# A change to a kernel

A Trainium2 kernel in Tile for eight cores. Each change is traced through the code before it is run; then its result is given, and at the end why.

## The inputs

From the reference program:

~~~python
kernel_name = 'mk_xattn_ffn_d1_seqx_r2_6a3d5d'
~~~

The reference program's inputs, by name, type and shape, before any split over the cores:

~~~text
x: bfloat16 [2, 2048, 512]
ctx_1024: bfloat16 [2, 128, 512]
L0_xattn_Wq: bfloat16 [512, 512]
L0_xattn_Wk: bfloat16 [512, 512]
L0_xattn_Wv: bfloat16 [512, 512]
L0_xattn_Wo: bfloat16 [512, 512]
L0_xattn_gq: bfloat16 [32]
L0_xattn_bq: bfloat16 [32]
L0_xattn_gk: bfloat16 [32]
L0_xattn_bk: bfloat16 [32]
L0_ffn_Win: bfloat16 [512, 64]
L0_ffn_bin_: bfloat16 [64]
L0_ffn_W1: bfloat16 [64, 16]
L0_ffn_b1: bfloat16 [64, 16]
L0_ffn_W2: bfloat16 [64, 16]
L0_ffn_b2: bfloat16 [64]
L0_ffn_Wout: bfloat16 [64, 512]
L0_ffn_bout: bfloat16 [512]
~~~

## The kernel

This version passes the check below.

~~~python
import concourse.bass as bass
import concourse.tile as tile
from concourse import mybir
from concourse.libnrt import PhysicalAddress
from concourse.replica_groups import get_dma_mask_from_physical, logical_to_physical_core_id
BF = mybir.dt.bfloat16
F32 = mybir.dt.float32
ACT = mybir.ActivationFunctionType
ALU = mybir.AluOpType
AX = mybir.AxisListType
ENG = mybir.EngineType
D = 512
H = 16
HD = 32
KV = 128
M = 64
NT = 4
EPS = 1e-5
SCALE = 1.0 / float(HD) ** 0.5
BOUND = 30.0
ORDER = (
    "cT cTe n10 consts na0 rl0 n11 rx0 k na1 ke n30 gp gpp g4 xT0 gc tm kc xTe0 gb q0 n12 n13 na2 na3 ksq kv "
    "tme qe0 fpp rl1 rx1 c0 fpe kln nm1 kex n32 n31 xT1 sq0 fpc xT2 xTe1 v0 xTe2 fpw ln0 q1 q2 ex0 n33 kn qe1 "
    "cb c1 qe2 qn0 ec kt xT3 kte sq1 xTe3 c2 sq2 v1 s0b s0a ln1 vv vx q3 e0a qe3 av0a ex1 v2 r0a e0b av0b ln2 "
    "ex2 o0a qn1 cs r0b s1b s1a c3 o0b e1a cse oT0 wi0 av1a oTe0 wo0 qn2 r1a o1a e1b av1b sq3 r1b v3 o1b s2b "
    "x2e0 bn0 ln3 s2a nT0 e2a nTe0 ba0 oT1 rsl0 oTe1 wi1 ex3 sg0 wo1 rsx0 e2b sb0 st0 fpool ste0 av2a bn1 h0 "
    "x2e1 ba1 nT1 nTe1 rsl1 qn3 rsx1 r2a s3b hh0 s3a o2a av2b sg1 g0 r2b sb1 o2b st1 gT0 fi0 f0 ste1 oT2 wi2 "
    "y0 h1 oTe2 hh1 wo2 bn2 e3b g1 e3a x2e2 ba2 fl gT1 av3a r3a av3b nT2 rsl2 nTe2 fi1 f1 rsx2 r3b y1 o3a sg2 "
    "o3b oT3a wi3 sb2 oTe3a oT3b st2 wo3a oTe3b ste2 wo3b x2e3b h2 hh2 x2e3a nT3b nT3a g2 nTe3b bn3 flp ba3 "
    "nTe3a fi2 gT2 flx rsl3 rsx3 sg3 f2 sb3 y2 fi3 st3 ste3 h3a h3b hh3a hh3b g3a g3b gT3 f3 y3a y3b"
).split()
ON_ACT = frozenset((
    "cTe ke xTe0 xTe2 xTe3 x2e0 ste0 x2e1 nTe1 sb1 gT0 y0 x2e2 gT1 nTe2 y1 oTe3a oTe3b x2e3b x2e3a nTe3b nTe3a "
    "sb3 y2 gT3 y3a"
).split())
ON_POOL = frozenset((
    "n32 n33 qn0 qn1 qn2 qn3"
).split())
HALVED = "3"
POST = "oT oTe wi wo x2e bn ba rsl rsx nT nTe sg sb st ste h hh g gT fi f y".split()
HEAT = {"": 4, "cT": 3}
def input_shard_spec():
    return {
        "x": ("core_a", ("core_b", "hbm"), None),
        "ctx_1024": ("core_a", None, None),
    }
def kernel(tc, ins, outs):
    nc = tc.nc
    out = outs[0]
    x = ins["x"]
    ctx = ins["ctx_1024"]
    xt_view = x[:, :, :].rearrange("b (p t) d -> p (b t) d", t=NT)
    out_view = out[:, :, :].rearrange("b (r p t) d -> p (b r) t d", t=NT, p=128)
    from contextlib import ExitStack
    with ExitStack() as es:
        const = es.enter_context(tc.tile_pool(name="const", bufs=1))
        work = es.enter_context(tc.tile_pool(name="work", bufs=NT))
        ps_s = es.enter_context(tc.tile_pool(name="ps_s", bufs=2, space=bass.MemoryType.PSUM))
        ps = es.enter_context(tc.tile_pool(name="ps", bufs=4, space=bass.MemoryType.PSUM))
        recvs = [const.tile([128, 8, NT, D], BF, name=f"recv{i}") for i in range(2)]
        ysends = [const.tile([128, NT, D], BF, name=f"ysend{i}") for i in range(2)]
        cc = es.enter_context(tc.collective(replica_groups=[list(range(8))], shared_outs=[r[:] for r in recvs],
                                         sems=4 * (NT + len(HALVED))))
        nc.scalar.preload_act_table_set("natural_log_exp_and_others")
        x_sb = const.tile([128, NT, D], BF, name="x_sb")
        c_sb = const.tile([128, D], BF, name="c_sb")
        wk = const.tile([128, 4, D], BF, name="wk")
        wq = const.tile([128, 4, D], BF, name="wq")
        wv = const.tile([128, 4, D], BF, name="wv")
        wo = const.tile([128, 4, D], BF, name="wo")
        win = const.tile([128, 4, M], BF, name="win")
        wout = const.tile([M + 1, D], BF, name="wout")
        gv = const.tile([HD, 3], BF, name="gv")
        fp = const.tile([M, 50], BF, name="fp")
        def wview(n):
            return ins[n][:, :].rearrange("(k p) n -> p k n", p=128)
        nc.sync.dma_start(c_sb[:], ctx[0, :, :])
        for t in range(2):
            nc.sync.dma_start(x_sb[:, t], xt_view[:, t])
        nc.sync.dma_start(wk[:], wview("L0_xattn_Wk"))
        for i, n in enumerate(("gq", "gk", "bq")):
            nc.sync.dma_start(gv[:, i:i + 1], ins["L0_xattn_" + n][:].unsqueeze(1))
        nc.sync.dma_start(wq[:], wview("L0_xattn_Wq"))
        for t in range(2, NT):
            nc.sync.dma_start(x_sb[:, t], xt_view[:, t])
        nc.sync.dma_start(wv[:], wview("L0_xattn_Wv"))
        nc.sync.dma_start(wo[:], wview("L0_xattn_Wo"))
        nc.sync.dma_start(win[:], wview("L0_ffn_Win"))
        nc.sync.dma_start(wout[0:M, :], ins["L0_ffn_Wout"][:, :])
        nc.sync.dma_start(wout[M:M + 1, :], ins["L0_ffn_bout"][:].unsqueeze(0))
        ident = const.tile([128, 128], BF, name="ident")
        blk = const.tile([128, 4, HD], BF, name="blk")
        dup = const.tile([M, 2, M], BF, name="dup")
        eye2 = const.tile([128, M], BF, name="eye2")
        mean = const.tile([128, 128], BF, name="mean")
        epst = const.tile([128, 1], F32, name="epst")
        gT4 = const.tile([M + 1, NT, 128], BF, name="gT4")
        nc.vector.memset(epst[:], EPS)
        nc.vector.memset(blk[:], 1.0 / HD)
        nc.vector.memset(mean[:], 1.0 / D)
        nc.vector.memset(gT4[M:M + 1, :, :], 1.0)
        with tc.manual_schedule(engines={ENG.Pool}):
            nc.gpsimd.memset(ident[:], 1.0)
            nc.gpsimd.affine_select(out=ident[:], in_=ident[:], pattern=[[-1, 128]], compare_op=ALU.is_equal,
                                    fill=0.0, base=0, channel_multiplier=1)
            nc.gpsimd.affine_select(out=blk[:], in_=blk[:], pattern=[[-HD, 4], [0, HD]], compare_op=ALU.is_ge,
                                    fill=0.0, base=0, channel_multiplier=1)
            nc.gpsimd.affine_select(out=blk[:], in_=blk[:], pattern=[[HD, 4], [0, HD]], compare_op=ALU.is_ge,
                                    fill=0.0, base=HD - 1, channel_multiplier=-1)
            nc.gpsimd.dma_start(fp[:, 0:16], ins["L0_ffn_W1"][:, :])
            nc.gpsimd.dma_start(fp[:, 16:32], ins["L0_ffn_b1"][:, :])
            nc.gpsimd.dma_start(fp[:, 32:48], ins["L0_ffn_W2"][:, :])
            nc.gpsimd.dma_start(fp[:, 48:49], ins["L0_ffn_bin_"][:].unsqueeze(1))
            nc.gpsimd.dma_start(fp[:, 49:50], ins["L0_ffn_b2"][:].unsqueeze(1))
            nc.gpsimd.tensor_copy(dup[:], ident[0:M, 0:M].unsqueeze(1).to_broadcast([M, 2, M]))
            nc.gpsimd.tensor_tensor(eye2[:], ident[:, 0:M], ident[:, M:2 * M], ALU.add)
        blk2 = blk[:].rearrange("p a b -> p (a b)")
        cen = const.tile([128, 128], BF, name="cen")
        zeros = const.tile([128, 512], BF, name="zeros")
        nc.vector.memset(zeros[:], 0.0)
        one = const.tile([HD, 1], BF, name="one")
        nc.vector.memset(one[:], 1.0)
        warm = ps_s.tile([128, 2, 4, 128], F32, name="warm", tag="s")
        def heat(n):
            for _ in range(n):
                nc.tensor.matmul(warm[:, 0].rearrange("p a b -> p (a b)"), zeros[:, 0:128], zeros[:],
                                 start=True, stop=True)
        rep = const.tile([HD, 4, HD], BF, name="rep")
        gp = const.tile([HD, 2], BF, name="gp")
        gsq = const.tile([HD, 2], F32, name="gsq")
        gfl = const.tile([HD, 2], BF, name="gfl")
        flag = const.tile([1, 1], mybir.dt.int32, name="flag")
        g4 = const.tile([128, 2], F32, name="g4")
        gc = const.tile([128, 128], BF, name="gc")
        tmat = const.tile([128, 128], BF, name="tmat")
        gbsel = const.tile([128, 4], BF, name="gbsel")
        cT = const.tile([128, 4, 128], BF, name="cT")
        kT = const.tile([128, 4, 128], BF, name="kT")
        kn = const.tile([128, 4, 128], BF, name="kn")
        kt = const.tile([128, 4, 128], BF, name="kt")
        ec = const.tile([128, H], F32, name="ec")
        vx = const.tile([128, H, HD + 1], BF, name="vx")
        pf = const.tile([128, 25], F32, name="pf")
        bb = const.tile([128, 8], F32, name="bb")
        w1e = const.tile([128, 8, 128], BF, name="w1e")
        nb1e = const.tile([128, 8, 128], BF, name="nb1e")
        w2sel = const.tile([128, 8, M], BF, name="w2sel")
        wb = const.tile([M, 16], F32, name="wb")
        gcon = const.tile([M, 1], F32, name="gcon")
        winc = const.tile([128, 4, M], BF, name="winc")
        mv1 = const.tile([128, NT, 2], F32, name="mv1")
        rs1 = const.tile([128, NT, 1], F32, name="rs1")
        nm1 = const.tile([128, NT, 1], F32, name="nm1")
        out_set = [0]
        P = {}
        S = {}
        def psum(n, shape, dt=F32):
            P[n] = ps.tile(shape, dt, name="p_" + n, tag="m")
            return P[n]
        def sbuf(n, t, shape, dt=BF):
            S[n + t] = work.tile(shape, dt, name=n)
            return S[n + t]
        def evac(n, dst, src):
            if n in ON_ACT:
                nc.scalar.copy(dst, src)
            else:
                nc.vector.tensor_copy(dst, src)
        def transposes(n, en, src, ks):
            mm = en in ON_ACT
            p = psum(n, [128, len(ks), 128], F32 if mm else BF)
            for z, k in enumerate(ks):
                blk_k = src[:, k * 128:(k + 1) * 128]
                if mm:
                    nc.tensor.matmul(p[:, z, :], blk_k, ident[:], start=True, stop=True)
                else:
                    nc.tensor.transpose(p[:, z, :], blk_k, ident[:])
        def proj_T(n, w, rhsT):
            p = psum(n, [128, 4, 128])
            for dt in range(4):
                for k in range(4):
                    nc.tensor.matmul(p[:, dt, :], w[:, k, dt * 128:(dt + 1) * 128], rhsT[:, k, :],
                                     start=(k == 0), stop=(k == 3))
        def rsqrt_eps(dst, tmp, var):
            nc.scalar.activation(tmp, var, ACT.Ln, bias=epst[0:var.shape[0], 0:1])
            nc.scalar.activation(dst, tmp, ACT.Exp, scale=-0.5)
        def consts():
            nc.vector.tensor_tensor(cen[:], ident[:], blk2, ALU.subtract)
            nc.vector.tensor_copy(rep[:], ident[0:HD, 0:HD].unsqueeze(1).to_broadcast([HD, 4, HD]))
        def gp_():
            nc.vector.tensor_tensor(gp[:, 0:1], gv[:, 0:1], gv[:, 1:2], ALU.mult)
            nc.vector.tensor_tensor(gp[:, 1:2], gv[:, 2:3], gv[:, 1:2], ALU.mult)
        def fl():
            nc.gpsimd.tensor_tensor(gsq[:], gp[:], gp[:], ALU.mult)
            nc.gpsimd.tensor_scalar(gfl[:], gsq[:], BOUND * BOUND / HD, None, ALU.is_gt)
        def flp():
            p = psum("flp", [1, 1])
            for z in range(2):
                nc.tensor.matmul(p[:], one[:], gfl[:, z:z + 1], start=(z == 0), stop=(z == 1))
        def flx():
            nc.vector.tensor_copy(flag[:], P["flp"][:])
        def gpp():
            nc.tensor.matmul(psum("gpp", [128, 2])[:], rep[:].rearrange("p a b -> p (a b)"), gp[:],
                             start=True, stop=True)
        def g4_():
            nc.vector.tensor_copy(g4[:], P["gpp"][:])
        def gc_():
            nc.vector.tensor_scalar(gc[:], cen[:], g4[:, 0:1], None, ALU.mult)
        def gb_():
            nc.vector.tensor_scalar(gbsel[:], blk[:, :, 0], g4[:, 1:2], float(HD), ALU.mult, ALU.mult)
        def tm():
            nc.tensor.matmul(psum("tm", [128, 128])[:], cen[:], gc[:], start=True, stop=True)
        def tme():
            nc.vector.tensor_copy(tmat[:], P["tm"][:])
        def cT_():
            transposes("cT", "cTe", c_sb, range(4))
        def cTe():
            evac("cTe", cT[:], P["cT"][:])
        def k_():
            proj_T("k", wk, cT)
        def ke():
            evac("ke", kT[:], P["k"][:])
        def kc():
            nc.tensor.matmul(psum("kc", [128, 4, 128])[:], cen[:], kT[:], start=True, stop=True)
        def ksq():
            nc.scalar.activation(sbuf("sq", "k", [128, 4, 128])[:], P["kc"][:], ACT.Square)
        def kv():
            nc.tensor.matmul(psum("kv", [128, 4, 128])[:], blk2, S["sqk"][:], start=True, stop=True)
        def kln():
            nc.scalar.activation(sbuf("lnv", "k", [128, 4, 128], F32)[:], P["kv"][:], ACT.Ln, bias=epst[:, 0:1])
        def kex():
            nc.scalar.activation(sbuf("rr", "k", [128, 4, 128])[:], S["lnvk"][:], ACT.Exp, scale=-0.5)
        def kn_():
            nc.vector.tensor_tensor(kn[:], P["kc"][:], S["rrk"][:], ALU.mult)
        def kt_():
            nc.tensor.matmul(psum("kt", [128, 4, 128])[:], tmat[:], kn[:], start=True, stop=True)
        def kte():
            evac("kte", kt[:], P["kt"][:])
        def cb():
            p = psum("cb", [128, H])
            for dt in range(4):
                nc.tensor.matmul(p[:, dt * 4:dt * 4 + 4], kn[:, dt, :], gbsel[:], start=True, stop=True)
        def ec_():
            nc.scalar.activation(ec[:], P["cb"][:], ACT.Exp, scale=SCALE)
        def vv():
            p = psum("vv", [128, H, HD])
            for k in range(4):
                nc.tensor.matmul(p[:].rearrange("p h d -> p (h d)"), cT[:, k, :], wv[:, k, :],
                                 start=(k == 0), stop=(k == 3))
        def vx_():
            nc.vector.tensor_tensor(vx[:, :, 0:HD], P["vv"][:], ec[:].unsqueeze(2).to_broadcast([128, H, HD]), ALU.mult)
            nc.vector.tensor_copy(vx[:, :, HD:HD + 1], ec[:].unsqueeze(2))
        def fpp():
            nc.tensor.matmul(psum("fpp", [128, 50])[:], dup[:].rearrange("p a b -> p (a b)"), fp[:],
                             start=True, stop=True)
        def fpe():
            p = P["fpp"]
            nc.vector.tensor_copy(pf[:, 24:25], p[:, 48:49])
            for jj in range(2):
                sl = slice(jj * M, (jj + 1) * M)
                nc.vector.tensor_copy(pf[sl, 0:24].rearrange("p (i j) -> p i j", i=3),
                                      p[sl, 0:48].rearrange("p (i j) -> p i j", i=3)[:, :, jj * 8:jj * 8 + 8])
        def fpw():
            nc.vector.scalar_tensor_tensor(bb[:], pf[:, 0:8], pf[:, 24:25], pf[:, 8:16], ALU.mult, ALU.add)
        def fpc():
            nc.vector.scalar_tensor_tensor(wb[:], fp[:, 0:16], pf[0:M, 24:25], fp[:, 16:32], ALU.mult, ALU.add)
            nc.vector.tensor_tensor(wb[:], wb[:], fp[:, 32:48], ALU.mult)
            nc.vector.tensor_reduce(gcon[:], wb[:], AX.X, ALU.add)
            nc.vector.tensor_tensor(gcon[:], gcon[:], fp[:, 49:50], ALU.add)
        def fpool():
            nc.gpsimd.tensor_copy(w1e[:], pf[:, 0:8].unsqueeze(2).to_broadcast([128, 8, 128]))
            nc.gpsimd.tensor_scalar(nb1e[:], bb[:].unsqueeze(2).to_broadcast([128, 8, 128]), -1.0, 0.0,
                                    ALU.mult, ALU.add)
            nc.gpsimd.tensor_tensor(w2sel[:], eye2[:].unsqueeze(1).to_broadcast([128, 8, M]),
                                    pf[:, 16:24].unsqueeze(2).to_broadcast([128, 8, M]), ALU.mult)
        def cs_():
            p = psum("cs", [128, M])
            for k in range(4):
                nc.tensor.matmul(p[:], mean[:], win[:, k, :], start=(k == 0), stop=(k == 3))
        def cse():
            nc.vector.tensor_tensor(winc[:], win[:], P["cs"][:].unsqueeze(1).to_broadcast([128, 4, M]), ALU.subtract)
        def n1(t, i):
            nc.vector.bn_stats(sbuf("l1st", t, [128, 6], F32)[:], x_sb[:, i, :])
        def na(t, i):
            nc.vector.bn_aggr(mv1[:, i, :], S["l1st" + t][:])
        def rl(t, i):
            j = 1 if i == 0 else NT
            nc.scalar.activation(rs1[:, i:j, :], mv1[:, i:j, 1:2], ACT.Ln, bias=epst[:, 0:1])
        def rx(t, i):
            j = 1 if i == 0 else NT
            nc.scalar.activation(rs1[:, i:j, :], rs1[:, i:j, :], ACT.Exp, scale=-0.5)
        def nm(t, i):
            nc.gpsimd.tensor_tensor(nm1[:, 1:NT, :], mv1[:, 1:NT, 0:1], rs1[:, 1:NT, :], ALU.mult)
            nc.gpsimd.tensor_scalar(nm1[:, 1:NT, :], nm1[:, 1:NT, :], -1.0, 0.0, ALU.mult, ALU.add)
        def n3(t, i):
            xh = sbuf("xh", t, [128, D])
            if "n3" + t in ON_POOL:
                nc.gpsimd.tensor_scalar(xh[:], x_sb[:, i, :], rs1[:, i, :], nm1[:, i, :], ALU.mult, ALU.add)
            else:
                nc.vector.tensor_scalar(xh[:], x_sb[:, i, :], mv1[:, i, 0:1], rs1[:, i, :], ALU.subtract, ALU.mult)
        def xT(t, i):
            transposes("xT" + t, "xTe" + t, S["xh" + t], range(4))
        def xTe(t, i):
            evac("xTe" + t, sbuf("xT", t, [128, 4, 128])[:], P["xT" + t][:])
        def q(t, i):
            proj_T("q" + t, wq, S["xT" + t])
        def qe(t, i):
            evac("qe" + t, sbuf("qT", t, [128, 4, 128])[:], P["q" + t][:])
        def c(t, i):
            nc.tensor.matmul(psum("c" + t, [128, 4, 128])[:], cen[:], S["qT" + t][:], start=True, stop=True)
        def sq(t, i):
            nc.scalar.activation(sbuf("sq", t, [128, 4, 128])[:], P["c" + t][:], ACT.Square)
        def v(t, i):
            nc.tensor.matmul(psum("v" + t, [128, 4, 128])[:], blk2, S["sq" + t][:], start=True, stop=True)
        def ln(t, i):
            nc.scalar.activation(sbuf("lnv", t, [128, 4, 128], F32)[:], P["v" + t][:], ACT.Ln, bias=epst[:, 0:1])
        def ex(t, i):
            nc.scalar.activation(sbuf("rr", t, [128, 4, 128])[:], S["lnv" + t][:], ACT.Exp, scale=-0.5)
        def qn(t, i):
            e_ = nc.gpsimd if "qn" + t in ON_POOL else nc.vector
            e_.tensor_tensor(sbuf("qn", t, [128, 4, 128])[:], S["qT" + t][:], S["rr" + t][:], ALU.mult)
        def s(t, i, h):
            if h == "b":
                return
            ps4 = [ps_s.tile([128, 2, 4, 128], F32, name="p_s", tag="s") for _ in "ab"]
            P["s" + t + "a"], P["s" + t + "b"] = ps4
            for dt in range(4):
                for r in range(4):
                    nc.tensor.matmul(ps4[r // 2][:, r % 2, dt, :], kt[r * HD:(r + 1) * HD, dt, :],
                                     S["qn" + t][r * HD:(r + 1) * HD, dt, :], start=True, stop=True)
        def e(t, i, h):
            nc.scalar.activation(sbuf("pr" + h, t, [128, 2, 4, 128])[:], P["s" + t + h][:], ACT.Exp, scale=SCALE)
        def av(t, i, h):
            p = psum("av" + t + h, [128, 2, 4, HD + 1])
            for rr in range(2):
                r = "ab".index(h) * 2 + rr
                for dt in range(4):
                    nc.tensor.matmul(p[:, rr, dt, :], S["pr" + h + t][:, rr, dt, :], vx[:, dt * 4 + r, :],
                                     start=True, stop=True)
        def r(t, i, h):
            nc.vector.reciprocal(sbuf("rd" + h, t, [128, 2, 4, 1], F32)[:], P["av" + t + h][:, :, :, HD:HD + 1])
        def o(t, i, h):
            if "o" + t not in S:
                sbuf("o", t, [128, H, HD])
            ov = S["o" + t][:].rearrange("p (a r) d -> p r a d", r=4)
            r0 = "ab".index(h) * 2
            nc.vector.tensor_tensor(ov[:, r0:r0 + 2], P["av" + t + h][:, :, :, 0:HD],
                                    S["rd" + h + t][:].to_broadcast([128, 2, 4, HD]), ALU.mult)
        def half(h, n):
            return range(n) if h is None else range("ab".index(h) * n // 2, ("ab".index(h) + 1) * n // 2)
        def cols(h):
            return slice(half(h, D)[0], half(h, D)[-1] + 1)
        def oT(t, i, h=None):
            n = t + (h or "")
            transposes("oT" + n, "oTe" + n, S["o" + t][:].rearrange("p h d -> p (h d)"), half(h, 4))
        def oTe(t, i, h=None):
            n = t + (h or "")
            evac("oTe" + n, sbuf("oT", n, [128, len(half(h, 4)), 128])[:], P["oT" + n][:])
        def wi(t, i):
            nc.tensor.matmul(psum("wo" + t, [128, D])[:], ident[:], x_sb[:, i, :], start=True, stop=False)
        def wo_(t, i, h=None):
            for z, k in enumerate(half(h, 4)):
                nc.tensor.matmul(P["wo" + t][:], S["oT" + t + (h or "")][:, z, :], wo[:, k, :], start=False, stop=(k == 3))
        def x2e(t, i, h=None):
            if "x2" + t not in S:
                sbuf("x2", t, [128, D])
            evac("x2e" + t + (h or ""), S["x2" + t][:, cols(h)], P["wo" + t][:, cols(h)])
        def bn(t, i):
            nc.vector.bn_stats(sbuf("l2st", t, [128, 6], F32)[:], P["wo" + t][:])
        def ba(t, i):
            nc.vector.bn_aggr(sbuf("mv", t, [128, 2], F32)[:], S["l2st" + t][:])
        def rsl(t, i):
            nc.scalar.activation(sbuf("rs", t, [128, 1], F32)[:], S["mv" + t][:, 1:2], ACT.Ln, bias=epst[:, 0:1])
        def rsx(t, i):
            nc.scalar.activation(S["rs" + t][:], S["rs" + t][:], ACT.Exp, scale=-0.5)
        def nT(t, i, h=None):
            n = t + (h or "")
            transposes("nT" + n, "nTe" + n, S["x2" + t], half(h, 4))
        def nTe(t, i, h=None):
            if "nT" + t not in S:
                sbuf("nT", t, [128, 4, 128])
            ks = half(h, 4)
            evac("nTe" + t + (h or ""), S["nT" + t][:, ks[0]:ks[-1] + 1, :], P["nT" + t + (h or "")][:])
        def sg(t, i):
            p = psum("sg" + t, [128, M])
            for k in range(4):
                nc.tensor.matmul(p[:], S["nT" + t][:, k, :], winc[:, k, :], start=(k == 0), stop=(k == 3))
        def sb(t, i):
            d = sbuf("sd", t, [128, 2, M])
            src = P["sg" + t][:].unsqueeze(1).to_broadcast([128, 2, M])
            if "sb" + t in ON_ACT:
                nc.scalar.activation(d[:], src, ACT.Copy, scale=S["rs" + t][:, 0:1])
            else:
                nc.vector.tensor_scalar(d[:], src, S["rs" + t][:, 0:1], None, ALU.mult)
        def st(t, i):
            nc.tensor.matmul(psum("st" + t, [128, 128])[:], S["sd" + t][:].rearrange("p a m -> p (a m)"),
                             ident[:], start=True, stop=True)
        def ste(t, i):
            evac("ste" + t, sbuf("sT", t, [128, 128])[:], P["st" + t][:])
        def h_(t, i, h=None):
            n = len(half(h, 8))
            j = slice(half(h, 8)[0], half(h, 8)[-1] + 1)
            nc.vector.tensor_tensor(sbuf("h", t + (h or ""), [128, n, 128])[:],
                                    S["sT" + t][:].unsqueeze(1).to_broadcast([128, n, 128]), w1e[:, j, :], ALU.mult)
        def hh(t, i, h=None):
            n = t + (h or "")
            j = slice(half(h, 8)[0], half(h, 8)[-1] + 1)
            nc.vector.tensor_tensor(S["h" + n][:], S["h" + n][:], nb1e[:, j, :], ALU.max)
        def g(t, i, h=None):
            if "g" + t not in P:
                psum("g" + t, [M, 128])
            for z, j in enumerate(half(h, 8)):
                nc.tensor.matmul(P["g" + t][:], w2sel[:, j, :], S["h" + t + (h or "")][:, z, :],
                                 start=(j == 0), stop=(j == 7))
        def gT_(t, i):
            if "gT" + t in ON_ACT:
                nc.scalar.activation(gT4[0:M, i, :], P["g" + t][:], ACT.Identity, bias=gcon[:, 0:1])
            else:
                nc.vector.tensor_scalar(gT4[0:M, i, :], P["g" + t][:], gcon[:, 0:1], None, ALU.add)
        def fi(t, i):
            nc.tensor.matmul(psum("f" + t, [128, D])[:], ident[:], S["x2" + t][:], start=True, stop=False)
        def f(t, i):
            nc.tensor.matmul(P["f" + t][:], gT4[:, i, :], wout[:], start=False, stop=True)
        def y(t, i, h=None):
            evac("y" + t + (h or ""), ysends[out_set[0]][:, i, cols(h)], P["f" + t][:, cols(h)])
        steps = dict(consts=consts, gp=gp_, fl=fl, flp=flp, flx=flx, gpp=gpp, g4=g4_, gc=gc_, gb=gb_, tm=tm, tme=tme, cT=cT_, cTe=cTe, k=k_,
                     ke=ke, kc=kc, ksq=ksq, kv=kv, kln=kln, kex=kex, kn=kn_, kt=kt_, kte=kte, cb=cb, ec=ec_, vv=vv,
                     vx=vx_, fpp=fpp, fpe=fpe, fpw=fpw, fpc=fpc, fpool=fpool, cs=cs_, cse=cse)
        tile_steps = dict(n1=n1, na=na, rl=rl, rx=rx, nm=nm, n3=n3, xT=xT, xTe=xTe, q=q, qe=qe, c=c, sq=sq, v=v, ln=ln,
                          ex=ex, qn=qn, s=s, e=e, av=av, r=r, o=o, oT=oT, oTe=oTe, wi=wi, wo=wo_, x2e=x2e, bn=bn,
                          ba=ba, rsl=rsl, rsx=rsx, nT=nT, nTe=nTe, sg=sg, sb=sb, st=st, ste=ste, h=h_, hh=hh, g=g,
                          gT=gT_, fi=fi, f=f, y=y)
        with tc.manual_schedule(engines={ENG.PE, ENG.Activation, ENG.DVE, ENG.Pool}):
            heat(HEAT[""])
            for name in ORDER:
                if name in steps:
                    steps[name]()
                elif name[-1] in "ab":
                    tile_steps[name[:-2]](name[-2], int(name[-2]), name[-1])
                else:
                    tile_steps[name[:-1]](name[-1], int(name[-1]))
                heat(HEAT.get(name, 0))
        def exchange(z0, pieces):
            recv, ysend = recvs[z0], ysends[z0]
            sems = cc.sems[z0 * 2 * (NT + len(HALVED)):]
            for arm in tc.SwitchCoreId([ENG.Pool, ENG.SP], n=256):
                lr = arm.logical % 8
                base = (arm.logical - lr) % 128
                def phys(rank):
                    return logical_to_physical_core_id(base + rank, arm.pa.node_id)
                def mask(rank):
                    return get_dma_mask_from_physical(phys(rank), phys(0))
                if lr == 0 and z0 == 0:
                    cc.wait_entry_barrier(synchronizes=[])
                for j, (t, c) in enumerate(pieces):
                    if lr == 0:
                        nc.sync.dma_start(out_view[:, 0, t, c], ysend[:, t, c])
                        for z, (lo, hi) in enumerate(((1, 4), (4, 8))):
                            inc = sum(bin(mask(o)).count("1") for o in range(lo, hi))
                            cc.wait_inc(sems[2 * j + z], inc, acquire=[recv[:, lo:hi, t, c]])
                            nc.sync.dma_start(out_view[:, lo:hi, t, c], recv[:, lo:hi, t, c])
                    else:
                        pa = PhysicalAddress.from_phys(phys(0), node_id=arm.pa.node_id)
                        cc.remote_dma(recv[:, lr, t, c], ysend[:, t, c], remote_sem=sems[2 * j + lr // 4],
                                      pid=pa.pnc, routing_id=pa.rid, dma_engine_mask=mask(lr))
        exchange(0, [(int(n[1]), cols(n[2:] or None)) for n in ORDER if n[0] == "y"])
        unsafe = nc.values_load(flag[0:1, 0:1], min_val=0, max_val=2 * HD)
        with tc.If(unsafe > 0):
            out_set[0] = 1
            gbB = const.tile([128, 128], BF, name="gbB")
            nc.vector.tensor_copy(gbB[:], g4[:, 1:2].to_broadcast([128, 128]))
            vv()
            nc.vector.tensor_copy(vx[:, :, 0:HD], P["vv"][:])
            for i in range(NT):
                t = str(i)
                sbuf("o", t, [128, H, HD])
                ov = S["o" + t][:].rearrange("p (a r) d -> p r a d", r=4)
                for r_ in range(4):
                    sm = psum("sm", [128, 4, 128])
                    rows = slice(r_ * HD, (r_ + 1) * HD)
                    for dt in range(4):
                        nc.tensor.matmul(sm[:, dt, :], S["qn" + t][rows, dt, :], kt[rows, dt, :], start=True, stop=False)
                        nc.tensor.matmul(sm[:, dt, :], gbB[rows, :], kn[rows, dt, :], start=False, stop=True)
                    mx = work.tile([128, 4, 1], F32, name="mx")
                    nc.vector.tensor_reduce(mx[:, :, 0], sm[:], AX.X, ALU.max)
                    sd_ = work.tile([128, 4, 128], F32, name="sd_")
                    nc.vector.tensor_tensor(sd_[:], sm[:], mx[:].to_broadcast([128, 4, 128]), ALU.subtract)
                    pm = work.tile([128, 4, 128], BF, name="pm")
                    nc.scalar.activation(pm[:], sd_[:], ACT.Exp, scale=SCALE)
                    den = work.tile([128, 4, 1], F32, name="den")
                    nc.vector.tensor_reduce(den[:, :, 0], pm[:], AX.X, ALU.add)
                    nc.vector.reciprocal(den[:], den[:])
                    pt = psum("pt", [128, 4, 128], BF)
                    for dt in range(4):
                        nc.tensor.transpose(pt[:, dt, :], pm[:, dt, :], ident[:])
                    pT = work.tile([128, 4, 128], BF, name="pT")
                    nc.vector.tensor_copy(pT[:], pt[:])
                    av_ = psum("avm", [128, 4, HD])
                    for dt in range(4):
                        nc.tensor.matmul(av_[:, dt, :], pT[:, dt, :], vx[:, dt * 4 + r_, 0:HD], start=True, stop=True)
                    nc.vector.tensor_tensor(ov[:, r_], av_[:], den[:].to_broadcast([128, 4, HD]), ALU.mult)
                for key in ("x2", "nT"):
                    S.pop(key + t)
                P.pop("g" + t)
                for name in POST:
                    tile_steps[name](t, i)
            exchange(1, [(i, cols(None)) for i in range(NT)])
~~~

## The check

Each version is built for the chip and then run in the instruction-level simulator with its race detector on. The run must end, and the outputs must be finite and agree with the reference within bounds. A version can fail by a data race, a semaphore race, a deadlock, NaN or inf, wrong values, a read of memory that it has not written, or a refusal by the build. The simulator fills memory that was never written with NaN and refuses most reads of bytes that still belong to an earlier tile. Tile gives a tile its slot at its first write; tiles of one tag take their slots in the order in which the code first writes them, while other ready work may be reordered; a deadlock over slots is found when the kernel is built.

## Change 1, to the kernel above

~~~diff
--- before.py
+++ after.py
@@ -19,22 +19,22 @@
 SCALE = 1.0 / float(HD) ** 0.5
 BOUND = 30.0
 ORDER = (
-    "cT cTe n10 consts na0 rl0 n11 rx0 k na1 ke n30 gp gpp g4 xT0 gc tm kc xTe0 gb q0 n12 n13 na2 na3 ksq kv "
-    "tme qe0 fpp rl1 rx1 c0 fpe kln nm1 kex n32 n31 xT1 sq0 fpc xT2 xTe1 v0 xTe2 fpw ln0 q1 q2 ex0 n33 kn qe1 "
-    "cb c1 qe2 qn0 ec kt xT3 kte sq1 xTe3 c2 sq2 v1 s0b s0a ln1 vv vx q3 e0a qe3 av0a ex1 v2 r0a e0b av0b ln2 "
-    "ex2 o0a qn1 cs r0b s1b s1a c3 o0b e1a cse oT0 wi0 av1a oTe0 wo0 qn2 r1a o1a e1b av1b sq3 r1b v3 o1b s2b "
-    "x2e0 bn0 ln3 s2a nT0 e2a nTe0 ba0 oT1 rsl0 oTe1 wi1 ex3 sg0 wo1 rsx0 e2b sb0 st0 fpool ste0 av2a bn1 h0 "
-    "x2e1 ba1 nT1 nTe1 rsl1 qn3 rsx1 r2a s3b hh0 s3a o2a av2b sg1 g0 r2b sb1 o2b st1 gT0 fi0 f0 ste1 oT2 wi2 "
-    "y0 h1 oTe2 hh1 wo2 bn2 e3b g1 e3a x2e2 ba2 fl gT1 av3a r3a av3b nT2 rsl2 nTe2 fi1 f1 rsx2 r3b y1 o3a sg2 "
-    "o3b oT3a wi3 sb2 oTe3a oT3b st2 wo3a oTe3b ste2 wo3b x2e3b h2 hh2 x2e3a nT3b nT3a g2 nTe3b bn3 flp ba3 "
-    "nTe3a fi2 gT2 flx rsl3 rsx3 sg3 f2 sb3 y2 fi3 st3 ste3 h3a h3b hh3a hh3b g3a g3b gT3 f3 y3a y3b"
+    "n10 consts na0 n11 cT cTe rl0 rx0 k na1 ke n30 gp fl flp flx gpp xT0 g4 gc tm xTe0 kc gb n12 n13 na2 ksq "
+    "q0 na3 rl1 rx1 tme qe0 kv nm1 fpp c0 fpe kln kex sq0 n31 n32 xT1 n33 xTe1 kn xT2 fpw v0 fpool kt fpc q1 "
+    "xTe2 q2 kte qe1 ln0 ex0 c1 qn0 cb s0b s0a xT3 qe2 sq1 xTe3 ec v1 c2 e0b ln1 sq2 vv q3 vx v2 av0b ex1 qe3 "
+    "qn1 e0a ln2 r0b av0a ex2 r0a c3 o0b cs s1b sq3 s1a o0a oT0 cse e1b v3 oTe0 wi0 e1a wo0 av1b x2e0 av1a ln3 "
+    "qn2 r1b ex3 s2b s2a nT0 r1a o1b o1a wi1 oT1 bn0 qn3 e2a nTe0 av2a e2b ba0 oTe1 sg0 r2a rsl0 rsx0 s3b sb0 "
+    "s3a o2a e3a av2b wo1 st0 r2b o2b bn1 ste0 x2e1 oT2 ba1 av3a oTe2 e3b r3a wi2 nT1 h0 rsl1 wo2 o3a hh0 nTe1 "
+    "rsx1 av3b sg1 g0 bn2 x2e2 sb1 nT2 r3b fi0 gT0 ba2 nTe2 o3b st1 oT3a f0 ste1 oT3b oTe3a y0 wi3 sg2 wo3a "
+    "oTe3b rsl2 h1 hh1 wo3b rsx2 sb2 g1 bn3 st2 ste2 x2e3b x2e3a gT1 nT3b ba3 fi1 f1 nTe3b h2 rsl3 nT3a y1 "
+    "nTe3a fi2 rsx3 fi3 hh2 sg3 g2 gT2 sb3 st3 ste3 f2 h3a y2 h3b hh3a g3a hh3b g3b gT3 f3 y3a y3b"
 ).split()
 ON_ACT = frozenset((
-    "cTe ke xTe0 xTe2 xTe3 x2e0 ste0 x2e1 nTe1 sb1 gT0 y0 x2e2 gT1 nTe2 y1 oTe3a oTe3b x2e3b x2e3a nTe3b nTe3a "
-    "sb3 y2 gT3 y3a"
+    "cTe ke xTe0 xTe1 xTe2 sb0 x2e1 oTe2 nTe1 x2e2 sb1 gT0 nTe2 oTe3a y0 oTe3b sb2 x2e3b x2e3a gT1 nTe3b y1 "
+    "nTe3a sb3 ste3 y2 gT3 y3b"
 ).split())
 ON_POOL = frozenset((
-    "n32 n33 qn0 qn1 qn2 qn3"
+    "n33 qn1 qn2 qn3"
 ).split())
 HALVED = "3"
 POST = "oT oTe wi wo x2e bn ba rsl rsx nT nTe sg sb st ste h hh g gT fi f y".split()
@@ -60,7 +60,7 @@
         recvs = [const.tile([128, 8, NT, D], BF, name=f"recv{i}") for i in range(2)]
         ysends = [const.tile([128, NT, D], BF, name=f"ysend{i}") for i in range(2)]
         cc = es.enter_context(tc.collective(replica_groups=[list(range(8))], shared_outs=[r[:] for r in recvs],
-                                         sems=4 * (NT + len(HALVED))))
+                                         sems=2 * NT + 2))
         nc.scalar.preload_act_table_set("natural_log_exp_and_others")
         x_sb = const.tile([128, NT, D], BF, name="x_sb")
         c_sb = const.tile([128, D], BF, name="c_sb")
@@ -441,7 +441,6 @@
                 heat(HEAT.get(name, 0))
         def exchange(z0, pieces):
             recv, ysend = recvs[z0], ysends[z0]
-            sems = cc.sems[z0 * 2 * (NT + len(HALVED)):]
             for arm in tc.SwitchCoreId([ENG.Pool, ENG.SP], n=256):
                 lr = arm.logical % 8
                 base = (arm.logical - lr) % 128
@@ -451,18 +450,19 @@
                     return get_dma_mask_from_physical(phys(rank), phys(0))
                 if lr == 0 and z0 == 0:
                     cc.wait_entry_barrier(synchronizes=[])
-                for j, (t, c) in enumerate(pieces):
+                for j, t in enumerate(pieces):
+                    sems = cc.sems[2 * (z0 * NT + j):]
                     if lr == 0:
-                        nc.sync.dma_start(out_view[:, 0, t, c], ysend[:, t, c])
+                        nc.sync.dma_start(out_view[:, 0, t], ysend[:, t])
                         for z, (lo, hi) in enumerate(((1, 4), (4, 8))):
                             inc = sum(bin(mask(o)).count("1") for o in range(lo, hi))
-                            cc.wait_inc(sems[2 * j + z], inc, acquire=[recv[:, lo:hi, t, c]])
-                            nc.sync.dma_start(out_view[:, lo:hi, t, c], recv[:, lo:hi, t, c])
+                            cc.wait_inc(sems[z], inc, acquire=[recv[:, lo:hi, t]])
+                            nc.sync.dma_start(out_view[:, lo:hi, t], recv[:, lo:hi, t])
                     else:
                         pa = PhysicalAddress.from_phys(phys(0), node_id=arm.pa.node_id)
-                        cc.remote_dma(recv[:, lr, t, c], ysend[:, t, c], remote_sem=sems[2 * j + lr // 4],
+                        cc.remote_dma(recv[:, lr, t], ysend[:, t], remote_sem=sems[lr // 4],
                                       pid=pa.pnc, routing_id=pa.rid, dma_engine_mask=mask(lr))
-        exchange(0, [(int(n[1]), cols(n[2:] or None)) for n in ORDER if n[0] == "y"])
+        exchange(0, list(dict.fromkeys(int(n[1]) for n in ORDER if n[0] == "y")))
         unsafe = nc.values_load(flag[0:1, 0:1], min_val=0, max_val=2 * HD)
         with tc.If(unsafe > 0):
             out_set[0] = 1
@@ -503,4 +503,4 @@
                 P.pop("g" + t)
                 for name in POST:
                     tile_steps[name](t, i)
-            exchange(1, [(i, cols(None)) for i in range(NT)])
+            exchange(1, [slice(0, NT)])
~~~

### Trace

1. Hunks in order.
   - `ORDER` is rewritten, so first writes and last reads of tags `m` (4 one-bank slots) and `s` (2 two-bank slots) move, along with the work tags.
   - `ON_ACT` and `ON_POOL` change: xTe1, sb0, oTe2, sb2, ste3, y3b go to Activation. x2e0, ste0, x2e's partner y3a go to DVE. n32 and qn0 leave Pool for DVE.
   - `sems=2 * NT + 2` gives 10 semaphores instead of 20.
   - `exchange` drops its `sems` base, takes pieces without columns, and indexes `cc.sems[2 * (z0 * NT + j):]`.
   - Call 0 passes tile numbers; call 1 passes `[slice(0, NT)]`.

2. Semaphore indices. In call 0 the names starting with "y" are y0, y1, y2, y3a, y3b; `dict.fromkeys` leaves 0, 1, 2, 3. Trip j=0 uses sems 0,1; j=1 uses 2,3; j=3 uses 6,7. Call 1 has z0=1, j=0, so `cc.sems[8:]`, elements 0 and 1: sems 8,9. The highest is 9 of 10. No semaphore serves two pieces, so no wait can be met by another piece's increments.

3. Counts. Senders 1..3 use `sems[lr // 4]` = element 0, senders 4..7 element 1. The receiver's `inc` sums mask bits over 1..3 and 4..7. One remote DMA per sender per piece matches one term of the sum, in call 1 as well: the whole slice is a single DMA per sender and a single wait per group.

4. Shapes. `ysend[:, t]` with an integer is [128, 512]; `recv[:, lo:hi, t]` is [128, 3 or 4, 512], equal to `out_view[:, lo:hi, t]`. With the slice: `ysend[:, 0:4]` is [128,4,512], `recv[:, lr, 0:4]` the same, and `out_view[:, lo:hi, 0:4]` is [128, n, 4, 512]. Partitions stay in dim 0. Is tile 3 sent half finished? The send reads all of `ysend[:, 3]`, which overlaps the writes of both y3a and y3b, traced earlier in code; Tile makes the DMA depend on both.

5. Does tag `m` ever need a fifth slot? The live set, walked with the last reader of each tile:
   - cT, then empty after cTe; k, empty after ke; flp, empty after flx; gpp+xT0; tm, kc, q0 (3); kc, kv, fpp, c0 (4) until `fpe`.
   - `kn` frees kc. xT2, v0, kt, q1 (4); `xTe2` frees one and q2 makes 4: v0, kt, q1, q2. kte, qe1, ln0 free three.
   - q2, c1, cb, xT3 (4); freed by qe2, sq1, xTe3, ec. v1, c2; vv, q3; q3, v2, av0b (3).
   - av0b, av0a, c3 (3); av0a, c3, cs (3).
   - v3, wo0, av1b, av1a (4): wo0 stays because `bn0` comes later. ln3 frees v3, then nT0 makes 4: wo0, av1b, av1a, nT0. o1b and o1a free two; wi1 and oT1 make wo0, nT0, wo1, oT1 (4), then bn0 frees wo0.

6. The rest of that walk: wo1, oT1, av2a (3); wo1, av2a, sg0 (3); wo1, av2b, st0 (3). Then av3a, wo2, nT1 (3); wo2, av3b, sg1, g0 (4). bn2 and x2e2 free wo2, sb1 frees sg1, so nT2 and fi0 make av3b, g0, nT2, f0 (4). After gT0, nTe2, o3b: f0, st1, oT3a (3), then f0, oT3a, oT3b (3). oT3b, wo3, sg2 (3); wo3, g1, st2 (3). At the end f2, f3, sg3, g2 (4), then f2, f3, st3 (3), then f3, g3. Never five, so each slot wait looks back to readers already traced.

7. Tag `s`. `warm` is last written by the heat after cT, long before s0a. `s(…,"b")` returns; the "a" call makes both tiles, and e0b, e0a follow s0a. Both precede s1a; e1b, e1a precede s2a; e2a, e2b precede s3a. Two slots suffice. Row tiles r=0..3 write banks `r // 2`, `r % 2`, hence four distinct banks, which matters because the Trainium skill's PSUM page says different row tiles must not write one bank together.

8. Early front-end producers. `fl` follows `gp`; `flp` follows `fl`; `flx` writes `flag` before `values_load`. `gpp` needs `rep` from consts: earlier. tmat (tme) and kn precede kt; gb precedes cb; kte and qn0 precede s0a; ec and vv precede vx; vx precedes av0b. fpe, fpw precede fpool; fpool precedes h0; fpc precedes gT0; cse precedes sg0.
   Is rs1 ready? na1, na2, na3 all precede `rl1`, which covers 1:4; rx1 and nm1 precede n31, n32, n33. n31 and n32 on DVE use mv1 and rs1; n33 on Pool uses nm1.

9. Per-tile chains. t=0: o0b, o0a before oT0; oTe0 and wi0 before wo0; rsx0 before sb0; hh0 before g0; gT0 and fi0 before f0. t=1: r1a before o1a; wi1 before wo1; rsx1 and sg1 before sb1. t=2: rsx2 and sg2 before sb2; gT2 before f2. t=3: half "a" of oT reads heads 0..7, which contain r=0..3, so both o halves are needed: o3a and o3b precede oT3a. wo3a (k=0,1) precedes wo3b, whose k=3 stops the group. g3a starts and g3b stops. nTe3b and nTe3a precede sg3. No name is read before it is set.

10. Open accumulation groups. wi3, fi2 and fi3 stay open across other matmuls. Could a `start` elsewhere clear their bits? The skill puts the clear at one bank times the written quadrants; every `m` tile has its own bank while live, so none can.

11. Engine moves. `transposes` picks F32 matmul or BF transpose by the same ON_ACT name as the evacuation, so xT1 and oT2 switch to F32 [128,4,128], exactly 2 KiB. sb0 and sb2 use a Copy activation with a [128,1] scale. ste3 and y3b are PSUM reads on Activation. qn0 and n32 on DVE take SBUF inputs starting at partition 0. GpSimd gets no PSUM operand: n33, nm, qn, fl and fpool read SBUF. y3a on DVE and y3b on Activation read one bank, which Tile serialises.

12. Work tags with five tiles and four slots: sq, lnv, rr (k plus 0..3), oT and h (3a and 3b). The fifth rr is ex3, after kn; the fifth sq is sq3, after kv; oT3b comes after wo0; h3b after g0. The If branch pops x2, nT and g and remakes the rest, with names not halved, so y there writes full columns of ysends[1].

13. Weighing. No fault was found. The riskiest access is the single-slice send on sems 8 and 9, closed by `sems=2 * NT + 2` and the index `2 * (z0 * NT + j)`; next is the exact fill of four `m` slots, closed by the walk. The version is expected to pass.

Verdict before the run: it passes the check (chance of passing: 90 in 100).

### Result

The version passed the check.

## Why change 1 passed

A near version read memory that it had not written, or went out of bounds:

~~~text
concourse.bass_interp.WorkerFailure: Worker process crashed during simulation: 1 (exit code 1), 2 (exit code 1), 3 (exit code 1), 4 (exit code 1), 5 (exit code 1), 6 (exit code 1), 7 (exit code 1), 8 (exit code 1)
Worker 1 raised RuntimeError: Attempt to read data for sbuf tensor gcon_191 (id: 51) accessed memory that's uninitialized
(The other workers' errors are in this exception's `raised`, and on stderr.)
~~~

From that version to this one:

~~~diff
--- before.py
+++ after.py
@@ -20,20 +20,20 @@
 BOUND = 30.0
 ORDER = (
-    "cT n10 cTe consts na0 rl0 n11 k na1 rx0 ke n30 gp gpp g4 xT0 gc gb n12 n13 xTe0 tm kc q0 na2 ksq na3 tme "
-    "rl1 qe0 kv rx1 kln nm1 kex n31 n33 c0 xT1 xT3 sq0 v0 xTe1 xTe3 kn kt q1 cb ln0 kte n32 ex0 qe1 qn0 q3 c1 "
-    "s0b s0a qe3 xT2 ec sq1 fpp xTe2 v1 e0b fpe ln1 fpw ex1 vv q2 vx qn1 c3 fl av0b s1b qe2 e0a s1a sq3 r0b "
-    "av0a o0b cs r0a c2 e1b sq2 o0a av1b cse r1b oT0 o1b v2 v3 e1a ln2 oTe0 wi0 av1a ex2 r1a wo0 ln3 o1a oT1 "
-    "qn2 s2b s2a oTe1 ex3 e2b fpool e2a wi1 wo1 av2b bn0 qn3 ba0 x2e0 nT0 bn1 r2b rsl0 s3b nTe0 s3a av2a ba1 "
-    "x2e1 sg0 rsx0 o2b e3a r2a sb0 e3b nT1 st0 av3a o2a nTe1 r3a oT2 ste0 o3a h0 wi2 av3b oTe2 rsl1 r3b rsx1 "
-    "sg1 hh0 wo2 sb1 st1 ste1 o3b x2e2 g0 oT3a bn2 fi0 gT0 nT2 ba2 oTe3a f0 oT3b h1 y0 rsl2 hh1 wi3 wo3a nTe2 "
-    "rsx2 oTe3b sg2 wo3b bn3 sb2 g1 x2e3b x2e3a st2 fi1 gT1 ste2 nT3b ba3 h2 f1 nTe3b y1 nT3a flp flx fi2 "
-    "nTe3a rsl3 fi3 sg3 hh2 fpc rsx3 g2 sb3 st3 gT2 ste3 h3a f2 y2 h3b hh3a g3a hh3b g3b gT3 f3 y3b y3a"
+    "n10 consts na0 n11 cT cTe rl0 rx0 k na1 ke n30 gp fl flp flx gpp xT0 g4 gc tm xTe0 kc gb n12 n13 na2 ksq "
+    "q0 na3 rl1 rx1 tme qe0 kv nm1 fpp c0 fpe kln kex sq0 n31 n32 xT1 n33 xTe1 kn xT2 fpw v0 fpool kt fpc q1 "
+    "xTe2 q2 kte qe1 ln0 ex0 c1 qn0 cb s0b s0a xT3 qe2 sq1 xTe3 ec v1 c2 e0b ln1 sq2 vv q3 vx v2 av0b ex1 qe3 "
+    "qn1 e0a ln2 r0b av0a ex2 r0a c3 o0b cs s1b sq3 s1a o0a oT0 cse e1b v3 oTe0 wi0 e1a wo0 av1b x2e0 av1a ln3 "
+    "qn2 r1b ex3 s2b s2a nT0 r1a o1b o1a wi1 oT1 bn0 qn3 e2a nTe0 av2a e2b ba0 oTe1 sg0 r2a rsl0 rsx0 s3b sb0 "
+    "s3a o2a e3a av2b wo1 st0 r2b o2b bn1 ste0 x2e1 oT2 ba1 av3a oTe2 e3b r3a wi2 nT1 h0 rsl1 wo2 o3a hh0 nTe1 "
+    "rsx1 av3b sg1 g0 bn2 x2e2 sb1 nT2 r3b fi0 gT0 ba2 nTe2 o3b st1 oT3a f0 ste1 oT3b oTe3a y0 wi3 sg2 wo3a "
+    "oTe3b rsl2 h1 hh1 wo3b rsx2 sb2 g1 bn3 st2 ste2 x2e3b x2e3a gT1 nT3b ba3 fi1 f1 nTe3b h2 rsl3 nT3a y1 "
+    "nTe3a fi2 rsx3 fi3 hh2 sg3 g2 gT2 sb3 st3 ste3 f2 h3a y2 h3b hh3a g3a hh3b g3b gT3 f3 y3a y3b"
 ).split()
 ON_ACT = frozenset((
-    "cTe ke xTe0 xTe1 xTe3 x2e1 oTe2 sb1 ste1 x2e2 gT0 oTe3a nTe2 oTe3b sb2 x2e3b x2e3a gT1 nTe3b y1 nTe3a sb3 "
-    "ste3 y2 gT3 y3b"
+    "cTe ke xTe0 xTe1 xTe2 sb0 x2e1 oTe2 nTe1 x2e2 sb1 gT0 nTe2 oTe3a y0 oTe3b sb2 x2e3b x2e3a gT1 nTe3b y1 "
+    "nTe3a sb3 ste3 y2 gT3 y3b"
 ).split())
 ON_POOL = frozenset((
-    "n32 qn3"
+    "n33 qn1 qn2 qn3"
 ).split())
 HALVED = "3"
~~~

In `gT_`, both arms read `gcon`: Activation takes `bias=gcon[:, 0:1]`, DVE takes it as an add operand. The step `fpc` is the only writer, through its `tensor_reduce` and the following add. Tile orders a read after a write that the code has already issued; it cannot supply a write that the code issues later. This rule rests on the code and the simulator's refusal of unwritten bytes.

In the near version `ORDER` puts "gT0" and "gT1" well before "hh2 fpc rsx3 g2", so the first `gT0` activation reads `gcon` with no writer ahead of it. The message names "sbuf tensor gcon_191" as "uninitialized". It does not name the reader. By the code it is `gT0`, the first `gT` in that order: the only other readers are the later `gT` steps and the add inside `fpc`, which follows its own `tensor_reduce`.

The passing `ORDER` has "kt fpc q1", ahead of "fi0 gT0". `fpc` itself needs `pf`, which `fpe` writes earlier ("c0 fpe kln"). The kernel before the change also had `fpc` early ("sq0 fpc xT2"), so the reordering kept that protection. The new semaphore indexing also holds: call 0 uses 0 to 7 and call 1 uses 8 and 9, of `2 * NT + 2` = 10.

On a chip. No chip run of this version is shown, and a pass in the simulator leaves that open.

The trace in hindsight. The forecast was right. Step 8 decided it: "fpc precedes gT0" is exactly the order that the near version lacks. No step that the verdict rests on is false. Recounting confirms it: the `m` walk never exceeds four live tiles, semaphore indices end at 9 of 10, and the two `s` slots suffice. Step 1's list of moves to DVE is incomplete: `xTe3` also leaves `ON_ACT`. The same step wrongly calls `y3a` a partner of x2e; it is the other half of `y3b`. Step 13 named the single-slice send as the riskiest access, while the near run shows the order of parameter steps such as `fpc` was a real place to break. The pass settles for the simulator that the slot walk builds and that the per-tile exchange is ordered. Whether the run entered the `tc.If` branch is not shown.

To carry over. When a change reorders a list of named steps, check for each step that computes a shared constant, such as `fpc` for `gcon`, that it comes before the first reader of any tile, not only the nearest one.
